# A change to a kernel

A Trainium2 kernel in raw Bass. Each change is traced through the code before it is run; then its result is given, and at the end why.

## The inputs

From the reference program:

~~~python
kernel_name = 'mk_flamingo_gated_d4_seqx_r8_c6f1cf'
~~~

The reference program's inputs, by name, type and shape:

~~~text
x: float32 [4, 256, 128]
ctx_1024: float32 [4, 256, 128]
mask_BxSxS2_bk0: bool [4, 256, 256]
g_xattn: float32 [4]
g_ffn: float32 [4]
L0_xattn_Wq: float32 [128, 128]
L0_xattn_Wk: float32 [128, 128]
L0_xattn_Wv: float32 [128, 128]
L0_xattn_Wo: float32 [128, 128]
L0_ffn_W_Q: float32 [128, 128]
L0_ffn_W_K: float32 [128, 128]
L0_ffn_W_O: float32 [128, 128]
L0_ffn_W_inv: float32 [128, 128]
L0_ffn_V_fwd: float32 [8, 128, 64]
L0_ffn_W_fwd: float32 [8, 128, 64]
L0_ffn_U_fwd: float32 [8, 128, 64]
L0_ffn_b_fwd: float32 [8, 128]
L0_ffn_V_inv: float32 [8, 128, 64]
L0_ffn_W_inv_exp: float32 [8, 128, 64]
L0_ffn_U_inv: float32 [8, 128, 64]
L0_ffn_b_inv: float32 [8, 128]
L0_ffn_router_w1: float32 [128, 128]
L0_ffn_router_b1: float32 [128]
L0_ffn_router_w2: float32 [8, 128]
L0_ffn_router_b2: float32 [8]
L0_ffn_alpha_bi: float32 []
L0_ffn_expert_bias: float32 [8]
L1_xattn_Wq: float32 [1024, 128]
L1_xattn_Wkv: float32 [2048, 128]
L1_xattn_Wo: float32 [128, 1024]
L1_xattn_nbias: float32 [1]
L1_ffn_centroids: float32 [8, 128]
L1_ffn_gamma: float32 [8, 128]
L1_ffn_beta: float32 [8, 128]
L1_ffn_W1: float32 [8, 512, 128]
L1_ffn_b1: float32 [8, 512]
L1_ffn_W2: float32 [8, 128, 512]
L1_ffn_b2: float32 [8, 128]
L2_ffn_kernel: float32 [128, 128]
L2_ffn_bias: float32 [128]
L2_ffn_a: float32 [128, 16]
L2_ffn_b: float32 [16, 128]
L3_xattn_ln_l_w: float32 [128]
L3_xattn_ln_l_b: float32 [128]
L3_xattn_ln_c_w: float32 [128]
L3_xattn_ln_c_b: float32 [128]
L3_xattn_Wq: float32 [128, 1024]
L3_xattn_Wkv: float32 [128, 2048]
L3_xattn_Wo: float32 [1024, 128]
L3_xattn_bo: float32 [128]
L3_ffn_gate_w: float32 [8, 128]
L3_ffn_gate_k: float32 [8, 128, 512]
L3_ffn_up_k: float32 [8, 128, 512]
L3_ffn_down_k: float32 [8, 512, 128]
L3_ffn_sh_gate: float32 [128, 256]
L3_ffn_sh_up: float32 [128, 256]
L3_ffn_sh_down: float32 [256, 128]
~~~

## The kernel

This version passes the check below. Parts that the changes do not touch are left out, as marked.

~~~python
from contextlib import ExitStack
import numpy as np
import concourse.bass as bass
from concourse import mybir
F32 = mybir.dt.float32
F32R = mybir.dt.float32r
U8 = mybir.dt.uint8
ALU = mybir.AluOpType
ACT = mybir.ActivationFunctionType
AX = mybir.AxisListType
P = 128
B, S, D = 4, 256, 128
T = B * S
NT = T // P
H = 16
# ... lines 16 to 18 left out
GH = P // BLK
NG = H // GH
# ... lines 21 to 50 left out
class Order:
    def __init__(self, eng, sem):
        self.eng, self.sem = eng, sem
# ... lines 54 to 60 left out
    def done(self, ins):
        ins.then_inc(self.sem, 1)
        if self.i is None:
# ... lines 64 to 67 left out
    def wait(self):
        self.eng.wait_ge(self.sem, self.base if self.i is None else self.i * self.per + (self.base + self.local))
# ... lines 70 to 75 left out
        self.sem, self.per, self.passes = sem, per, passes
    def at(self, call, i, k):
        return i * self.per + (call * self.per * self.passes + k + START)
def build(nc, x, ctx_tok, ctx_t, mask, small, wa0, wf0, wb1, wf1, sel, wb3, wf3, out):
    stack = ExitStack()
    with stack:
# ... lines 82 to 92 left out
        ctok = sb("context_tokens", [P, NT, D])
# ... lines 94 to 109 left out
        RA0, RF0 = 0, NG * W_A
# ... lines 111 to 117 left out
        def col(name, a=0, n=None):
            at, width = SMALL[name]
            return sm[:, at + a:at + (width if n is None else a + n)]
# ... lines 121 to 131 left out
        s_dve = sem("vector_own_steps")
# ... lines 133 to 138 left out
        s_xn = sem("ln_tile_ready")
# ... lines 140 to 153 left out
        def norm_sums(dve, order, n, h, src):
            z = Z[n == 5]
            tiles = range(4 * h, 4 * h + 4)
            if src is xn:
# ... lines 158 to 166 left out
        def norm_tiles(dve, order, n, h, src, dst):
            z = Z[n == 5]
            at = slice(4 * h, 4 * h + 4)
            dve.wait_ge(s_ve, 2 * n + h + 1)
            dve.wait_ge(s_pow, 2 * n + h + 1)
            order.step(nc.vector.tensor_tensor(rt[:, :], z.rs[:, at], z.rs[:, at], ALU.mult))
            order.step(nc.vector.scalar_tensor_tensor(out=rt[:, :], in0=rt[:, :], scalar=-0.5, in1=z.ve[:, at],
                                                      op0=ALU.mult, op1=ALU.mult))
            order.step(nc.vector.scalar_tensor_tensor(out=z.rs[:, at], in0=rt[:, :], scalar=1.5, in1=z.rs[:, at],
                                                      op0=ALU.add, op1=ALU.mult))
            for t in range(4 * h, 4 * h + 4):
                nc.vector.tensor_scalar(dst[:, t, :], src[:, t, :], z.mv[:, t, 0:1], z.rs[:, t:t + 1],
                                        ALU.subtract, ALU.mult).then_inc(s_xn, 1)
        def norm_dve_tokens(dve, order, n, src, dst, meanwhile=None, tail=None, first=0):
            for h in range(first, 2):
                if tail is not None:
                    tail(h)
                norm_sums(dve, order, n, h, src)
            if meanwhile is not None:
                meanwhile()
            for h in range(2):
                norm_tiles(dve, order, n, h, src, dst)
# ... lines 189 to 200 left out
        def norm_act(act, m, f32=True, high=None, w=None, b=None, k=6):
            for h in range(2):
                act.wait_ge(s_xt, 2 * m + h + 1)
                act.wait_ge(s_xs, 2 * splits(m))
                if f32 and w is None:
                    ins = nc.scalar.activation(half(xf, h), bank(k + h), ACT.Copy)
                elif f32:
                    ins = nc.scalar.activation(half(xf, h), bank(k + h), ACT.Identity, bias=b, scale=w)
                if high is not None:
                    ins = nc.scalar.activation(half(high, h), bank(k + h), ACT.Copy)
                ins.then_inc(s_xf, 1)
        def norm_dve_split(dve, order, m, hi, lo, from_bank=True, k=6):
# ... lines 213 to 232 left out
        def back_half(dve, order, r, n, h, signal=None):
# ... lines 234 to 237 left out
            if signal is None:
# ... lines 239 to 241 left out
        A = signals("a", NG, yp=4, y=4, v=2, mx=16, red=16, m2=2, mt=2, yf=2, s=8, p=8, pv=4,
# ... lines 243 to 261 left out
        STEPS = 2 * NG
# ... lines 263 to 266 left out
        def a_selector(k, g, low):
            at = ((k * NG + g) * 2 + low) * P
# ... lines 269 to 289 left out
        def small_pe(pe, c, m):
            def at(name, k):
                pe.wait_ge(A[name].sem, A[name].at(c, 0, k))
# ... lines 293 to 295 left out
            def rows(x, k):
# ... lines 297 to 302 left out
                elif k:
# ... lines 304 to 308 left out
                nc.tensor.matmul(bank(a_bank(x, k)), a_selector(k, g, 1), half(lo, h), start=False, stop=True)\
                    .then_inc(A["yp"].sem, 1)
            def maxima(x, n):
# ... lines 312 to 320 left out
                last.then_inc(A["mx"].sem, 1)
            def maxima_back(x):
# ... lines 323 to 326 left out
                last.then_inc(A["mt"].sem, 1)
            def scores(x, u):
# ... lines 329 to 336 left out
                last.then_inc(A["s"].sem, 1)
            def values(x, b):
# ... lines 339 to 348 left out
                last.then_inc(A["pv"].sem, 1)
            def sums_back(x):
# ... lines 351 to 358 left out
                last.then_inc(A["rt"].sem, 1)
# ... lines 360 to 401 left out
                maxima(0, n)
                stream(2)
            stream(3)
            maxima_back(0)
            stream(2)
            for x in range(STEPS):
                slot(x)
            values(STEPS - 1, 1)
            sums_back(STEPS - 1)
        def small_selectors_act(act, c):
            if c == 0:
                act.wait_ge(ld["sel"], 32)
            for k in range(2):
                nc.scalar.activation(a_sel[:, 1024 * k:1024 * (k + 1)], raw_b[:, RSEL[k]:RSEL[k] + 1024], ACT.Copy)\
                    .then_inc(s_sel, 1)
        def small_act(act, c):
            if c == 0:
                act.wait_ge(s_va, 1)
            else:
                act.wait_ge(ld["ctx_tok"], 16)
            vsrc = a_vall if c == 0 else ctok[:, :, :].rearrange("p t d -> p (t d)")
            vsrc = vsrc.rearrange("p (t d) -> p t d", t=NT)
            def at(name, k):
                act.wait_ge(A[name].sem, A[name].at(c, 0, k))
            def stacked(x, k):
                at("yp", 2 * x + k + 1)
                src = bank(a_bank(x, k))
                if k:
                    if x >= 4:
                        at("s", 4 * (x - 4) + 4)
                    ins = nc.scalar.activation(half(a_ky, x % 4), src, ACT.Identity, bias=col("one_rows"))
                else:
                    if x >= 2:
                        at("yf", x - 1)
                    ins = nc.scalar.activation(half(a_y, x % 2), src, ACT.Copy)
                ins.then_inc(A["y"].sem, 1)
            def value_tiles(x):
                t = slice(4 * (x % 2), 4 * (x % 2) + 4)
                nc.scalar.activation(a_vg[:, t, :, 0:DH8],
                                     vsrc[:, t, (x // 2) * BLK:(x // 2 + 1) * BLK].rearrange("p t (j d) -> p t j d", j=GH),
                                     ACT.Copy).then_inc(A["v"].sem, 1)
            def sums(x):
                at("pv", 2 * x + 2)
                nc.scalar.activation(half(a_raw, x % 2), bank(4), ACT.Copy).then_inc(A["raw"].sem, 1)
            def weights(x, u):
                at("s", 4 * x + u + 1)
                if x:
                    at("pv", 2 * (x - 1) + u // 2 + 1)
                nc.scalar.activation(a_p[u], bank(2 * (u % 2), 2), ACT.Exp,
                                     scale=float(1.0 / np.sqrt(np.float32(DH8)))).then_inc(A["p"].sem, 1)
            def slot(x):
                weights(x, 0)
                if x + 2 < STEPS:
                    stacked(x + 2, 0)
                weights(x, 1)
                if x:
                    sums(x - 1)
                weights(x, 2)
                if x + 2 < STEPS:
                    stacked(x + 2, 1)
                weights(x, 3)
                if x and x + 1 < STEPS:
                    value_tiles(x + 1)
            for x in range(2):
                stacked(x, 0)
                stacked(x, 1)
            act.wait_ge(s_ainit, c + 1)
            for x in range(2):
                value_tiles(x)
            for x in range(STEPS):
                slot(x)
            sums(STEPS - 1)
        def small_pool(pool, c):
            for t in (a_m2, a_vg):
                nc.gpsimd.memset(t, 0.0).then_inc(s_acl, 1)
            pool.wait_ge(s_acl, 2 * (c + 1))
            nc.gpsimd.memset(a_vg[:, :, :, DH8:DH8 + 1], 1.0).then_inc(s_ainit, 1)
        def small_weights(dve):
            dve.wait_ge(ld["a0"], 16)
            wqk = raw_a[:, RA0:RA0 + 2 * P]
# ... lines 482 to 488 stand in the diff
                t, j = 4 * (x % 2) + 2 * (n // GH), n % GH
                at("mx", 8 * x + n + 1)
                nc.vector.tensor_reduce(a_nm[:, t:t + 2, j], bank(7 - n % 2).rearrange("p (e k) -> p e k", e=2),
                                        AX.X, ALU.max, negate=True).then_inc(A["red"].sem, 1)
            def minus(x):
                h = x % 2
                at("red", 8 * x + 8)
                nm = a_nm[:, 4 * h:4 * h + 4, :]
                hi = a_m2[:, 4 * h:4 * h + 4, :, 24]
                lo = a_m2[:, 4 * h:4 * h + 4, :, 25]
                order.step(nc.vector.tensor_copy(hi.bitcast(F32R), nm))
                nc.vector.tensor_tensor(lo.bitcast(F32R), nm, hi, ALU.subtract).then_inc(A["m2"].sem, 1)
            def queries(x):
                at("mt", x + 1)
                nc.vector.tensor_tensor(half(a_yf, x % 2), bank(6), half(a_y, x % 2).bitcast(F32), ALU.add)\
                    .then_inc(A["yf"].sem, 1)
            def normalise(x):
                at("rt", x + 1)
                h = x % 2
                sums = bank(5).rearrange("p (t j c) -> p t j c", t=4, j=GH)
                rec = a_rec[:, 4 * h:4 * h + 4, :]
                order.step(nc.vector.reciprocal(rec, sums[:, :, :, DH8]))
                nc.vector.tensor_tensor(
                    a_att[:, 4 * h:4 * h + 4, (x // 2) * BLK:(x // 2 + 1) * BLK].rearrange("p t (j d) -> p t j d", j=GH),
                    sums[:, :, :, 0:DH8], rec.unsqueeze(3).to_broadcast((P, 4, GH, DH8)), ALU.mult)\
                    .then_inc(A["att"].sem, 1)
            def slot(x):
                if x + 1 < STEPS:
# ... lines 517 to 522 stand in the diff
                    queries(x + 1)
            for n in range(8):
                largest(0, n)
            dve.wait_ge(s_ainit, c + 1)
            minus(0)
            queries(0)
            for x in range(STEPS):
                slot(x)
            if before_last is not None:
                before_last()
            normalise(STEPS - 1)
        def small_out_pe(pe):
            pe.wait_ge(A["att"].sem, A["att"].at(0, NG, 0))
            for h in range(2):
                for t in range(4 * h, 4 * h + 4):
                    last = nc.tensor.transpose(ps[:, h, (t % 4) * P:(t % 4 + 1) * P], a_att[:, t, :], ident)
                last.then_inc(s_ot, 1)
            tokens_pe(pe, a_att_t, col("wo0"), ((s_oc, 1), (s_oc, 2)))
        def small_out_act(act):
            for h in range(2):
                act.wait_ge(s_ot, h + 1)
                nc.scalar.activation(half(a_att_t, h), bank(h), ACT.Copy).then_inc(s_oc, 1)
        class Count:
            def __init__(self, name, total):
                self.sem, self.total = sem("w_" + name), total
            def wait(self, eng, c, n):
                if n > 0:
                    eng.wait_ge(self.sem, c * self.total + n)
        NG8 = 8 * NQ
        LAST = NQ - 1
        W = {n: Count(n, t) for n, t in dict(
            w=2 * NQ, qk=NG8, eh=NG8, el=NG8, vp=4 * NQ, va=4 * NQ, s=NG8, y=NG8, p=NG8, ps=NG8, pv=NG8, pvc=4 * NQ,
            dn=4 * NQ, rec=LAST + 4, row=16 * LAST, rb=32 * LAST, sp=4, nm=4 * LAST, at=4, o=2 * NQ, acc=2 * NQ).items()}
        w_q = (wr[:, 0:1024], wr[:, 1024:2048])
        w_k = (wr[:, 2048:3072], wr[:, 3072:4096])
        w_w = [(wr[:, a:a + 768], wr[:, a + 768:a + 1536]) for a in (6144, 4096)]
        w_v = wf[:, 0:2048].rearrange("p (t c) -> p t c", t=NT)
        w_p = [wf[:, 2048 + 1024 * k:3072 + 1024 * k] for k in range(3)]
        w_ps = [wf[:, 5120 + 512 * k:5632 + 512 * k] for k in range(2)]
        w_side = [t[:, a:a + 4096] for t, a in ((raw_b, 8192), (raw_a, 4096))]
        w_rb = [s[:, 0:2048] for s in w_side]
        w_rows = nc.dram_tensor("reciprocal_rows", (2 * 8, S), F32, kind="Internal").ap()
        w_pv = [[[t[:, a + 512 * k:a + 512 * (k + 1)] for k in range(4)] for t, a in ((wf, 6144), (s, 2048))]
                for s in w_side]
        w_rec, w_den = xf[:, 0:S], xf[:, S:2 * S]
        def wide_values(i, n, k):
            for t in range(2):
                tile = slice((2 * n + t) * P, (2 * n + t + 1) * P)
                last = mm3(ps[:, k, t * QW:(t + 1) * QW], (ch[:, tile], cl[:, tile]),
                           [v[:, 2 * QW:3 * QW] for v in w_w[i % 2]])
            last.then_inc(W["vp"].sem, 1)
        def wide_first_values_pe(pe, c):
            W["w"].wait(pe, c, 2)
            for n in range(4):
                wide_values(0, n, n)
        def wide_pe(pe, c, m, raw, r0):
            def at(name, n):
                W[name].wait(pe, c, n)
            def project(x):
                i, p, h = x // 4, x // 2 % 2, x % 2
                at("w", 2 * i + 2)
                at("el", 2 * x)
                for n in range(2):
                    w = [t[:, n * QW + p * P:n * QW + (p + 1) * P] for t in w_w[i % 2]]
                    src = (half(ch, h), half(cl, h)) if n else (half(xh, h), half(xl, h))
                    mm3(bank(6 + n), w, src).then_inc(W["qk"].sem, 1)
            def scores(g):
                b = g % 4
                at("el", 2 * (g // 2) + 2)
                at("y", g - 1)
                for kb in range(2):
                    keys = slice(b * S + kb * P, b * S + (kb + 1) * P)
                    for n, (kt, qt) in enumerate(((0, 0), (0, 1), (1, 0))):
                        for h in range(2):
                            rows = slice(DH * h, DH * (h + 1))
                            last = nc.tensor.matmul(ps[:, 2 * (g % 2) + h, kb * S:(kb + 1) * S], w_k[kt][rows, keys],
                                                    w_q[qt][rows, b * S:(b + 1) * S], start=n == 0, stop=n == 2)
                last.then_inc(W["s"].sem, 1)
            def values(g):
                b, p = g % 4, g // 4 % 2
# ... lines 603 to 613 left out
            def denominators(x):
# ... lines 615 to 619 left out
                elif not gathered:
# ... lines 621 to 693 left out
        def wide_act(act, c, func, bias):
            def at(name, n):
                W[name].wait(act, c, n)
# ... lines 697 to 718 left out
            def body(i):
                ahead = i < LAST
                for g in range(8):
# ... lines 722 to 724 left out
                    elif g < 4 or ahead:
# ... lines 726 to 742 left out
        def wide_pool(pool, c):
# ... lines 744 to 756 left out
            for g in range(NG8):
                add(g)
                i, k = g // 8 - 1, {3: 0, 4: 2, 5: 1, 6: 3}.get(g % 8)
                if i >= 0 and k is not None:
# ... lines 761 to 770 left out
        def wide_weights(dve, c, i, raw, r0, loaded=None):
            if loaded is not None:
# ... lines 773 to 783 left out
        def wide_dve(dve, order, c, raw, r0, between):
            def at(name, n):
                W[name].wait(dve, c, n)
# ... lines 787 to 806 left out
            def reciprocal(n):
# ... lines 808 to 810 left out
                elif n > LAST:
# ... lines 812 to 821 left out
                nc.vector.tensor_tensor(v, v, bank(5), ALU.mult).then_inc(W["at"].sem, 1)
# ... lines 823 to 865 left out
        def tokens_in(dve, order, n, src, halves=(0, 1)):
# ... lines 867 to 881 left out
        def split_stack(order, w, at, last=False):
# ... lines 883 to 911 left out
        def logits_pe(src, w, k, at=0, ready=None):
            for t in range(NT):
                if ready is not None and t % 4 == 0:
# ... lines 915 to 981 left out
            def at(i, name, k):
                pe.wait_ge(F[name].sem, F[name].at(0, i, k))
# ... lines 984 to 1038 left out
        def clear_pool(pool, n, t, *values):
# ... lines 1040 to 1042 left out
            if n is not None:
# ... lines 1044 to 1053 left out
            def at(i, name, k):
                dve.wait_ge(F[name].sem, F[name].at(0, i, k))
# ... lines 1056 to 1135 left out
                def at(name, k):
                    pe.wait_ge(G[name].sem, G[name].at(0, i, k))
# ... lines 1138 to 1166 left out
                def at(name, k):
                    act.wait_ge(G[name].sem, G[name].at(0, i, k))
# ... lines 1169 to 1189 left out
        def f1_piece(dve, i, s, k):
# ... lines 1191 to 1197 left out
            elif k == 1:
                ins = nc.vector.tensor_copy(hi[:, 512:1024], w2)
            elif k == 2:
# ... lines 1201 to 1203 left out
            elif k == 3:
# ... lines 1205 to 1230 left out
                def at(name, k):
                    dve.wait_ge(G[name].sem, G[name].at(0, i, k))
# ... lines 1233 to 1313 left out
                def at(name, k):
                    pe.wait_ge(K[name].sem, K[name].at(0, i, k))
# ... lines 1316 to 1345 left out
            def at(i, name, k):
                act.wait_ge(K[name].sem, K[name].at(0, i, k))
# ... lines 1348 to 1378 left out
        def f3_piece(dve, i, s, k):
# ... lines 1380 to 1384 left out
            elif k < 4:
# ... lines 1386 to 1394 left out
        def f3_dve(dve, order):
# ... lines 1396 to 1407 left out
            def at(i, name, k):
                dve.wait_ge(K[name].sem, K[name].at(0, i, k))
# ... lines 1410 to 1424 left out
            def next_weights(i, s, k, last_pass):
# ... lines 1426 to 1430 left out
                elif not last_pass:
                    f3_piece(dve, i + 1, 0, k)
                elif k < 2:
# ... lines 1434 to 1480 left out
        def _(sp):
# ... lines 1482 to 1494 left out
            load(ctok[:, :, :], ctx_tok, "ctx_tok")
# ... lines 1496 to 1518 left out
            clear_pool(pool, None, 3, (f_ones, 1.0), (f_wt.bitcast(F32), 0.0), (stk, 0.0))
            norm_pool(pool, 2)
            wide_pool(pool, 0)
            norm_pool(pool, 3)
            clear_pool(pool, 0, 5, (g_wt.bitcast(F32), 0.0), (stk, 0.0))
            f1_pool(pool)
            small_pool(pool, 1)
            norm_pool(pool, 4)
            norm_pool(pool, 5)
            norm_pool(pool, 6)
            norm_pool(pool, 7)
            norm_pool(pool, 8)
            wide_pool(pool, 1)
            norm_pool(pool, 9)
            clear_pool(pool, 1, 6, (k_wt.bitcast(F32), 0.0))
            f3_pool(pool)
        @block.scalar
        def _(act):
            start(act, (A, "y v p raw"), (F, "xs"), (G, "a cc"), (K, "sg ah cc"))
            act.wait_ge(ld["small"], 16)
            nc.scalar.activation(gate[:, :], col("gates"), ACT.Tanh).then_inc(s_gate, 1)
            norm_act(act, 0, f32=False, high=xh)
            small_selectors_act(act, 0)
            act.wait_ge(s_vp, 1)
            nc.scalar.activation(a_vall, bank(0, 2), ACT.Copy).then_inc(s_va, 1)
            small_project_act(act)
            small_act(act, 0)
            act.wait_ge(ld["rest"], 16)
            small_out_act(act)
            f0_compose_act(act)
            norm_act(act, 1, high=xh)
            f0_act(act)
            norm_act(act, 2, f32=False, high=xh, k=4)
            wide_act(act, 0, ACT.Square, col("nbias"))
            norm_act(act, 3, high=xh)
            f1_act(act)
            act.wait_ge(G["dn"].sem, G["dn"].at(0, PASSES, 0))
            small_selectors_act(act, 1)
            norm_act(act, 4, f32=False, high=xh)
            small_act(act, 1)
            norm_act(act, 5, w=col("ln_c_w"), b=col("ln_c_b"))
            norm_act(act, 6)
            norm_act(act, 7, w=col("ln_l_w"), b=col("ln_l_b"), k=4)
            wide_act(act, 1, ACT.Exp, 0.0)
            norm_act(act, 8, high=xh)
            f3_act(act)
        @block.vector
        def _(dve):
            order = Order(dve, s_dve)
            start(dve, (A, "red m2 yf att"), (F, "w z"), (G, "w al t"),
                  (K, "w a al t"))
            norm_dve_tokens(dve, order, 0, res, xn, None, lambda h: dve.wait_ge(ld[("x", "x1")[h]], 16))
            norm_dve_split(dve, order, 0, xh, xl)
            small_weights(dve)
            split_ctx(dve, order)
            dve.wait_ge(ld["rest"], 16)
            quant_dve_max(dve)
            dve.wait_ge(s_gate, 1)
            small_project_dve(dve)
            small_dve(dve, order, 0, lambda: (f0_scales(dve, order), mask_cap(dve, order)))
            quant_dve(dve, order)
            norm_dve_tokens(dve, order, 1, res, xn, None, lambda h: back_half(dve, order, 0, 0, h))
            norm_dve_split(dve, order, 1, xh, xl)
            f0_dve(dve, order)
            norm_dve_tokens(dve, order, 2, res, xn, lambda: wide_weights(dve, 0, 0, raw_b, RB1, ld["b1"]),
                            lambda h: back_half(dve, order, 1, 1, h))
            norm_dve_split(dve, order, 2, xh, xl, k=4)
            order.step(nc.vector.memset(xn[:, :, :], 0.0))
            def wide_half(c, n, h):
                W["acc"].wait(dve, c, 2 * LAST + h + 1)
                tokens_in(dve, order, n, xn, (h,))
            def wide_first(c, n, k):
                wide_half(c, n, 0)
                norm_sums(dve, order, k, 0, res)
            wide_dve(dve, order, 0, raw_b, RB1, lambda: wide_first(0, 2, 3))
            norm_dve_tokens(dve, order, 3, res, xn, lambda: f1_first(dve), lambda h: wide_half(0, 2, h), 1)
            norm_dve_split(dve, order, 3, xh, xl)
            f1_shifts_dve(dve, order)
            f1_dve(dve, order)
            tokens_in(dve, order, 3, xn)
# ... lines 1599 to 1616 stand in the diff
                r = xn[:, 4 * h:4 * h + 4, :]
                order.step(nc.vector.tensor_tensor(r, bank(6 + h).rearrange("p (t d) -> p t d", t=4),
                                                   col("quant_bias").unsqueeze(1).to_broadcast((P, 4, D)), ALU.add))
                tokens_in(dve, order, 5, xn, (h,))
            for h in range(2):
                quantised(h)
                norm_sums(dve, order, 7, h, res)
            wide_weights(dve, 1, 0, raw_a, RB3, ld["b3"])
            for h in range(2):
                norm_tiles(dve, order, 7, h, res, xn)
                norm_sums(dve, order, 8, h, xn)
            for h in range(2):
                norm_tiles(dve, order, 8, h, xn, xn)
            norm_dve_split(dve, order, 7, xh, xl, False)
            order.step(nc.vector.tensor_copy(xn[:, :, :], col("bo").unsqueeze(1).to_broadcast((P, NT, D))))
            wide_dve(dve, order, 1, raw_a, RB3, lambda: wide_first(1, 6, 9))
            norm_dve_tokens(dve, order, 9, res, xn, lambda: f3_first(dve), lambda h: wide_half(1, 6, h), 1)
            norm_dve_split(dve, order, 8, xh, xl)
            f3_dve(dve, order)
            for h in range(2):
                back_half(dve, order, 4, 7, h, s_res)
        @block.tensor
        def _(pe):
            start(pe, (A, "yp mx mt s pv rt"), (F, "x yw u"), (G, "up dn cb"), (K, "gu dn cb"))
            pe.wait_ge(ld["small"], 16)
            norm_pe(pe, 0, 0)
            pe.wait_ge(ld["ctx_t"], 16)
            for t in range(NT):
                last = nc.tensor.matmul(ps[:, t // 4, (t % 4) * P:(t % 4 + 1) * P], out_t[:, t * P:(t + 1) * P],
                                        col("wv0"), start=True, stop=True)
            last.then_inc(s_vp, 1)
            small_project_pe(pe)
            pe.wait_ge(s_va, 1)
            small_pe(pe, 0, 0)
            pe.wait_ge(ld["rest"], 16)
            quant_pe(pe)
            small_out_pe(pe)
            f0_compose_pe(pe)
            norm_pe(pe, 1, 1)
            f0_pe(pe, 1)
            wide_first_values_pe(pe, 0)
            norm_pe(pe, 2, 2, k=4)
            wide_pe(pe, 0, 2, raw_b, RB1)
            f1_shifts_pe(pe)
            norm_pe(pe, 3, 3)
            f1_pe(pe, 3)
            norm_pe(pe, 4, 4)
            small_pe(pe, 1, 4)
            norm_pe(pe, 5, 5, ctok)
            norm_pe(pe, 6, 6)
            pe.wait_ge(s_qw, 1)
            tokens_pe(pe, xf, q_w[:, :], ((s_xf, 2 * 6 + 1), (s_xf, 2 * 6 + 2)))
            pe.wait_ge(s_xs, 2 * splits(5) + 2)
            wide_first_values_pe(pe, 1)
            norm_pe(pe, 8, 7, k=4)
            wide_pe(pe, 1, 7, raw_a, RB3)
            norm_pe(pe, 9, 8)
            f3_pe(pe, 8)
def tokens_first(a):
    return np.ascontiguousarray(a.reshape(NT, P, D).transpose(1, 0, 2))
def selectors():
    a = np.zeros((P, 2, NG, 2, P), np.float32)
    for k, reps in enumerate((((0, 1), (2,)), ((0, 2), (1,)))):
        for low in range(2):
            for rep in reps[low]:
                for h in range(H):
                    for d in range(DH8):
                        a[h * DH8 + d, k, h // GH, low, BLK * (h % GH) + DH8 * rep + d] = 1
    return a.reshape(P, 4 * NG * P)
def kernel(**inputs):
    import concourse.bacc as _bacc
    from concourse.bass_utils import run_bass_kernel_spmd as _run
    arrays = layout({k: np.asarray(v) for k, v in inputs.items()})
    nc = _bacc.Bacc("TRN2", target_bir_lowering=False, num_devices=1)
    aps = {n: nc.dram_tensor("in_" + n, a.shape, mybir.dt.from_np(a.dtype), kind="ExternalInput").ap()
           for n, a in arrays.items()}
    out = nc.dram_tensor("out_tokens", (P, NT, D), F32, kind="ExternalOutput").ap()
    build(nc, out=out, **aps)
    r = _run(nc, [{"in_" + n: a for n, a in arrays.items()}], core_ids=[0])
    got = np.asarray(r.results[0]["out_tokens"])
# ... lines 1697 to 1701 left out
        at, width = SMALL[name]
# ... lines 1703 to 1790 left out
~~~

## The check

Each version is built for the chip and then run in the instruction-level simulator with its race detector on. The run must end, and the outputs must be finite and agree with the reference within bounds. A version can fail by a data race, a semaphore race, a deadlock, NaN or inf, wrong values, a read of memory that it has not written, or a refusal by the build. The simulator fills memory that was never written with NaN and refuses most reads of bytes that still belong to an earlier tile. The race detector takes semaphore waits and drains, with what follows from them, as order. Queue order serves between TensorE's matmuls and transposes, except in the row-tile case below; on another engine it does not order a compute instruction's write after an earlier compute instruction's read, whatever the distance. It also counts as data races, when nothing orders them, two engines on one PSUM bank and 32-partition quadrant, reads included; two matmuls from different row tiles of one tiling mode into one bank and quadrant; and two Pool instructions in which different Q7 cores both read or both write the same 16 partitions, the cores being counted from each operand's start partition. A wait on an engine's compute instruction covers its earlier compute instructions. Most reads of SBUF or PSUM bytes last written under another tensor's name are refused, padding included.

## Change 1, to the kernel above

~~~diff
--- before.py
+++ after.py
@@ -482,7 +482,7 @@
             nc.vector.tensor_copy(a_w[0], wqk).then_inc(s_aw, 1)
             dve.wait_ge(s_aw, 1)
             nc.vector.tensor_tensor(a_w[1], wqk, a_w[0].bitcast(F32), ALU.subtract).then_inc(s_aw, 1)
-        def small_dve(dve, order, c, before_last=None):
+        def small_dve(dve, order, c, aside=None, before_last=None):
             def at(name, k):
                 dve.wait_ge(A[name].sem, A[name].at(c, 0, k))
             def largest(x, n):
@@ -517,6 +517,8 @@
                     for n in range(8):
                         largest(x + 1, n)
                     minus(x + 1)
+                elif aside is not None:
+                    aside()
                 if x:
                     normalise(x - 1)
                 if x + 1 < STEPS:
@@ -1599,18 +1601,19 @@
             norm_dve_tokens(dve, order, 4, res, xn, None,
                             lambda h: back_half(dve, order, 2, 3, h))
             norm_dve_split(dve, order, 4, xh, xl)
-            def context_and_first():
+            def context():
                 for h in range(2):
                     norm_sums(dve, order, 5, h, ctok)
+                for h in range(2):
+                    norm_tiles(dve, order, 5, h, ctok, ctok)
+            def first_att():
                 dve.wait_ge(A["att"].sem, A["att"].at(1, NG, -1))
                 tokens_in(dve, order, 4, a_att, (0,))
                 norm_sums(dve, order, 6, 0, res)
-                for h in range(2):
-                    norm_tiles(dve, order, 5, h, ctok, ctok)
             def last_att(h):
                 dve.wait_ge(A["att"].sem, A["att"].at(1, NG, 0))
                 tokens_in(dve, order, 4, a_att, (h,))
-            small_dve(dve, order, 1, context_and_first)
+            small_dve(dve, order, 1, context, first_att)
             norm_dve_tokens(dve, order, 6, res, xn, lambda: norm_dve_split(dve, order, 5, ch, cl, False), last_att, 1)
             def quantised(h):
                 dve.wait_ge(s_rt, 2 * 3 + h + 1)
~~~

### Trace

1. The hunks in order:
   - `small_dve` gains `aside` ahead of `before_last`. The call with c=0 passes its lambda positionally, so that lambda now binds to `aside`.
   - `slot(x)` gains `elif aside is not None: aside()`. It runs only in the last slot, before `normalise(x - 1)`.
   - `context_and_first` splits into `context` (sums and tiles of norm 5, in place on `ctok`) and `first_att` (the `att` wait, `tokens_in`, sums of norm 6).
   - The c=1 call passes `context` as `aside` and `first_att` as `before_last`.

2. Sizes. The selector columns `BLK * (h % GH) + DH8 * rep + d` with three reps of 8, followed by columns 24 and 25 of `a_m2`, fit BLK=32. That gives GH=4, NG=4 and STEPS=8, so the last slot is x=7.

3. The c=0 call. The lambda `(f0_scales, mask_cap)` used to run after slot 7 and now runs in slot 7 before `normalise(6)`, which itself waits `at("rt", 7)`. `before_last` is None there. The bodies of both functions are left out, so which buffers they touch cannot be checked. The arguments are legal Python.

4. Does `context` read `ctok` before it is loaded? ACT does `act.wait_ge(ld["ctx_tok"], 16)` before its work with c=1. DVE by slot 7 has waited on `rt` values whose chain passes through ACT's `raw`. The load is therefore ordered before the DVE read.

5. Does `norm_tiles` for n=5 deadlock? It waits `s_ve` and `s_pow` at 11 and 12. Pool runs `small_pool(pool, 1)`, `norm_pool(pool, 4)`, `norm_pool(pool, 5)`. The sums of 5 are issued before those waits, and the sums of 6 feed only the later `norm_pool(pool, 6)`. While DVE waits, ACT and PE of step 7 already have `yf` 8, issued in slot 6. No cycle is visible.

6. Who else uses `ctok` now? `norm_tiles(dve, order, 5, h, ctok, ctok)` overwrites tiles 0..3 for h=0 and 4..7 for h=1. ACT for c=1 has `vsrc = ... ctok[:, :, :]`, and `value_tiles(x)` reads tiles `4 * (x % 2)` to +4, columns `(x // 2) * 32`. The last trip, x=7, reads tiles 4..7, columns 96..127. It must read raw values, before the overwrite. Is it ordered?

7. ACT places `value_tiles(x + 1)` at the end of `slot(x)`. So `value_tiles(7)` comes after `weights(6, 3)` in slot 6, and slot 7 begins with `weights(7, 0)`. `sums(5)` is in slot 6 after `weights(6, 1)`, ahead of `value_tiles(7)`; `sums(6)` is in slot 7, after it.

8. Old order: `normalise(6)` in DVE slot 7 waited `rt` 7, from `sums_back(6)` on PE, which consumes `raw` of `sums(6)`. That increment comes later on ACT than `value_tiles(7)`, and a wait on an engine's compute instruction covers its earlier compute instructions, so the in-place write was ordered.

9. New order: when `aside()` runs, DVE's latest waits are those of slot 6: `mx` up to 64, `red` 64, `normalise(5)` with `rt` 6, and `queries(7)` with `mt` 8. `rt` 6 rests on `sums(5)`, issued before `value_tiles(7)`, so it does not cover it. Then, beside VectorE's own steps through `order`, `context` adds only `s_ve` and `s_pow`, whose visible Pool side has no ACT link.

10. Can `mt` 8 cover it through PE? An ACT event after `value_tiles(7)` is `p` of `weights(7, 0)`, but that needs `scores(7, 0)`, which needs `queries(7)`, itself after `mt` 8; that is excluded. The remaining event is `v` 8 itself. The PE `slot` body is left out, yet the tail `values(STEPS - 1, 1)` after the loop puts `values(7, 0)` in slot 7, after its scores and weights. So `v` 8 reaches PE after `mt` 8.

11. The earlier trip: `value_tiles(6)` ends ACT slot 5, ahead of `sums(5)`, so `rt` 6 covers it. Tiles 0..3 are safe. Only h=1, tiles 4..7, meets the unordered read. The Trainium skill says that the engines are independent and that unsynced access to the same memory is a hazard, so nothing implicit supplies the order.

12. `first_att` keeps its `att` wait and still runs after slot 7. Nothing new appears there.

13. Weighing: the DVE write of `ctok` tiles 4..7 by norm 5 has no wait behind ACT's `value_tiles(7)`, because the change moved it ahead of the `rt` 7 wait that closed the pair. In time ACT may well read first, so values could come out right, but the detector takes only waits and drains, with what follows from them. The forecast is a data race on `ctok` between VectorE and ScalarE.

Verdict before the run: it fails with a data race (chance of passing: 6 in 100).

### Result

The version failed with a data race.

~~~text
RaceCondition: Single-core race (core 0)
WRITE(context_tokens) without proper synchronization with prior op READ(context_tokens) which is Activation instruction #409, but this WRITE is only synchronized with Activation instructions through #406.
Prior Instruction I-1421 : ACT Activation out=[dt.float32@work_set+1536:[[8192, 128], [32, 16], [1, 8]]] in=[dt.float32@context_tokens_set+608:[[1024, 128], [128, 4], [1, 32]], 0, 1, 0] func=ActivationFunctionType.Copy  update:S[a_v]++1
Current Instruction I-3543 : DVE TensorScalarPtr wait:S[vector_own_steps]>=232 out=[dt.float32@context_tokens_set+512:[[1024, 128], [1, 128]]] in=[dt.float32@context_tokens_set+512:[[1024, 128], [1, 128]], dt.float32@ln_mean_var_context_set+8:[[16, 128], [1, 1]], dt.float32@ln_rstd_context_set+4:[[8, 128], [1, 1]]] op0=AluOpType.subtract reverse0=False op1=AluOpType.mult reverse1=False apply_transpose=False is_tensor_scalar_addr=False is_scalar_tensor_tensor=False is_tensor_tensor_scan=False negate_second_output=False  update:S[ln_tile_ready]++1
~~~

## Trying a fix

Steps 9 to 11 found this fault. The READ, Activation #409, is `value_tiles(7)`: offset 608 is tile 4, column 96. The WRITE, I-3543, starts tile 4 at offset 512, but VectorE is ordered only through Activation #406. A wait on `v` supplies the order.

~~~diff
--- before.py
+++ after.py
@@ -1606,4 +1606,5 @@
                     norm_sums(dve, order, 5, h, ctok)
                 for h in range(2):
+                    dve.wait_ge(A["v"].sem, A["v"].at(1, NG, h - 1))
                     norm_tiles(dve, order, 5, h, ctok, ctok)
             def first_att():
~~~

With `v=2` and NG=4 the waits ask for 7 and 8 `v` increments of the second call: `value_tiles(6)` before tiles 0..3, `value_tiles(7)` before tiles 4..7. ScalarE reaches the latter in slot 6, before anything visible needs `normalise(6)`, so a deadlock is unlikely. The left-out PE slot and `signals` leave some risk, as does a later fault hidden behind this one. A pass is likely. Chance of passing: 90 in 100.

The patched version passed the check.

The run confirms the forecast in the simulator; the patched version was not run on a chip. The patch cures the fault and keeps `context` ahead of `normalise(6)`. It gives up an overlap of the second-half write with `value_tiles(7)`, and that unordered pair was the race. By step 11 the h=0 wait likely adds no order, and no run tested it alone. No printed place shows the same slip.

## Why change 1 failed

The deciding rule is the check's: only waits and drains, with what follows from them, order these two engines. Before the change, `at("rt", 7)` in `normalise(6)` protected the write, likely through the left-out `sums_back`.

On a chip nothing in the printed code holds the write behind the read either. The Trainium skill's architecture overview calls unsynced access to the same memory a real hazard. A late ACT would read normalised values as raw ones. Whether timing makes that happen was not run.

The trace in hindsight. Steps 8, 9 and 11 decided it, and they hold. The message's limit lies three Activation instructions before the read, which fits `sums(5)`, followed by two `weights` calls and `value_tiles(7)`.

Step 10 rested on the left-out PE `slot`, and step 9 on left-out Pool code for `s_ve` and `s_pow`. The result bears both out: no wait on the way to the write carried a later ACT event.

Step 5 found no deadlock, and the patched version runs to its end. It also clears the left-out `f0_scales` and `mask_cap` of step 3, in the simulator only.

To carry over. When a write is moved earlier in its engine's program, list the waits it used to follow and find which of them covered another engine's last access to those bytes. A wait for the count that this access gives its own semaphore restores the order; a wait on a later event that rests on it does too.
